# A change to a kernel

A Trainium2 kernel in raw Bass for eight cores. Each change is traced through the code before it is run; then its result is given, and at the end why.

## The inputs

From the reference program:

~~~python
kernel_name = 'mk_seq_postln_d1_jaxref_2048_572356'
def setup_inputs(seed: int = 0):
    np.random.seed(seed)
    _w = jnp.asarray
    def _L0_attn_setup():
        import jax, jax.numpy as jnp
        import numpy as np
        D_MODEL = 2048
        NHEAD = 16
        LN_EPS = 1e-05
        key = jax.random.key(seed)
        ks = jax.random.split(key, 6)
        scale = 1.0 / np.sqrt(D_MODEL)
        return {'x': jax.random.normal(ks[0], (4, 4096, D_MODEL), dtype=jnp.float32), 'Wq': jax.random.normal(ks[1], (D_MODEL, D_MODEL), dtype=jnp.float32) * scale, 'Wv': jax.random.normal(ks[2], (D_MODEL, D_MODEL), dtype=jnp.float32) * scale, 'Wg': jax.random.normal(ks[3], (D_MODEL, D_MODEL), dtype=jnp.float32) * scale, 'Wo': jax.random.normal(ks[4], (D_MODEL, D_MODEL), dtype=jnp.float32) * scale, 'beta': jnp.full((NHEAD,), -0.2, dtype=jnp.float32), 'ln_g': jnp.ones((D_MODEL,), dtype=jnp.float32), 'ln_b': jnp.zeros((D_MODEL,), dtype=jnp.float32)}
    _L0_attn_in = _L0_attn_setup()
    def _L0_ffn_setup():
        import jax, jax.numpy as jnp
        import numpy as np
        HIDDEN = 2048
        INTER = 8192
        BATCH, LOCAL_SEQ = (2, 4096)
        key = jax.random.key(seed)
        k1, k2, k3 = jax.random.split(key, 3)
        h_shard = jax.random.normal(k1, (BATCH, LOCAL_SEQ, HIDDEN), dtype=jnp.float32)
        w_gate_up = jax.random.normal(k2, (2 * INTER, HIDDEN), dtype=jnp.float32) * 0.02
        w_down = jax.random.normal(k3, (HIDDEN, INTER), dtype=jnp.float32) * 0.02
        return {'h_shard': h_shard, 'w_gate_up': w_gate_up, 'w_down': w_down}
    _L0_ffn_in = _L0_ffn_setup()
    _d = {
        "L0_attn_x": _L0_attn_in["x"],
        "L0_attn_Wq": _L0_attn_in["Wq"],
        "L0_attn_Wv": _L0_attn_in["Wv"],
        "L0_attn_Wg": _L0_attn_in["Wg"],
        "L0_attn_Wo": _L0_attn_in["Wo"],
        "L0_attn_beta": _L0_attn_in["beta"],
        "L0_attn_ln_g": _L0_attn_in["ln_g"],
        "L0_attn_ln_b": _L0_attn_in["ln_b"],
        "L0_ffn_w_gate_up": _L0_ffn_in["w_gate_up"],
        "L0_ffn_w_down": _L0_ffn_in["w_down"],
    }
    _x0 = _d["L0_attn_x"]
    _d["L0_attn_x"] = jax.random.normal(jax.random.fold_in(jax.random.key(seed), 1), (4, 2048, 2048), dtype=_x0.dtype)
    del _x0
    return _d
~~~

## The kernel

This version passes the check below. Parts that the changes do not touch are left out, as marked.

~~~python
import contextlib
import numpy as np
import concourse.bass as bass
import concourse.mybir as mybir
from concourse.bass_utils import run_bass_kernel_spmd
F32 = mybir.dt.float32
BF16 = mybir.dt.bfloat16
AF = mybir.ActivationFunctionType
ALU = mybir.AluOpType
AX = mybir.AxisListType
AP = bass.AP
D = 2048
TOK = 1024
INTER = 8192
H = 16
KT = D // 128
NCH = TOK // 128
NT = 512
NPAIR = INTER // 128
WP = 8
NW = NPAIR // WP
EPS = 1e-5
NPAN = 3 * KT - 4
RING = 8
GURING = 4
KB = 1024
def bank_of(g):
    return g if g < 8 else (g - 8) % 6
def panel_slot(i):
    return (4 + i) % RING
def panel_count(i):
    return (4 + i) // RING + (1 if panel_slot(i) >= 4 else 0)
def unit_of(u):
    return (u % 4, u // 4) if u < 8 else (u // 2, u % 2)
def pair_done(j):
    return 4 + j + 1 if j < 4 else 2 * j + 2
def build_program():
    nc = bass.Bass("TRN2", target_bir_lowering=False)
    dram = lambda n, sh: nc.dram_tensor(n, sh, F32, kind="ExternalInput").ap()
    x_t = dram("x_t", [128, KT * TOK])
    x_loc = dram("x_loc", [TOK, D])
    x_car = dram("x_car", [TOK, D])
    cflag = dram("cflag", [1, 1])
    wq0 = dram("wq0", [128, KT * 512])
    wpan = dram("wpan", [NPAN * 128, KT * 128])
    wo = dram("wo", [128, KT * D])
    wgu = dram("wgu", [NPAIR * 128, 2 * KT * 128])
    wd = dram("wd", [NW * 4 * 128, WP * 512])
    beta16 = dram("beta16", [1, H])
    lng_col = dram("lng_col", [128, KT])
    lnb_col = dram("lnb_col", [128, KT])
    out_loc = nc.dram_tensor("out_loc", [TOK, D], F32, kind="ExternalOutput").ap()
    es = contextlib.ExitStack()
    sem = lambda n: es.enter_context(nc.semaphore(n))
    small = lambda n, sh, dt: es.enter_context(nc.sbuf_tensor(n, sh, dt))
    arena = small("arena", [128, 192 * KB // 4], F32)
    base = nc.sbuf_base - 192 * KB
    RA, RB, RC, RD = base, base + 32 * KB, base + 64 * KB, base + 128 * KB
    at = lambda n, sh, dt, off: nc.alloc_sbuf_tensor_at(n, sh, dt, offset=off)
    act = at("act", [128, NCH * D], BF16, RA)
    xT = at("xT", [128, KT * TOK], BF16, RB)
    gu = at("gu", [128, GURING * 2 * D], BF16, RB)
    wo_s = at("wo_s", [128, KT * D], BF16, RC)
    xcar = at("xcar", [128, NCH * D], BF16, RC + 32 * KB)
    hbuf = at("hbuf", [128, 2 * WP * TOK], BF16, RC)
    wd_s = at("wd_s", [128, 4 * WP * 512], BF16, RC + 32 * KB)
    ring = at("ring", [128, RING * KT * 128], BF16, RD)
    gate = at("gate", [128, 8 * TOK], BF16, RD + 32 * KB)
    st = at("st", [128, TOK], F32, RD + 48 * KB)
    sq = at("sq", [128, TOK], F32, RD + 52 * KB)
    s1 = at("s1", [128, TOK], F32, RD + 56 * KB)
    s2 = at("s2", [128, TOK], F32, RD + 60 * KB)
    acc = at("acc", [128, NCH * D], F32, RD)
# ... lines 74 to 86 left out
    rcol = small("rcol", [128, NCH], F32)
# ... lines 88 to 90 left out
    epsc = small("epsc", [128, 1], F32)
# ... lines 92 to 98 left out
    P = [es.enter_context(nc.psum_tensor(f"p{i}", [128, 512], F32)) for i in range(8)]
    def act_k(k, n2=None):
        if n2 is None:
            return AP(act, k * 128, [[NCH * D, 128], [D, NCH], [1, 128]])
        return AP(act, n2 * 4 * D + k * 128, [[NCH * D, 128], [D, 4], [1, 128]])
    def as_chunks(t, width, off, n):
        return AP(t, off, [[width, 128], [128, n], [1, 128]])
    d_small = sem("d_small")
    d_st = [sem(f"d_st{i}") for i in range(9)]
    d_ring = [sem(f"d_ring{i}") for i in range(RING)]
    d_car, d_wo = sem("d_car"), sem("d_wo")
    d_xr = [sem(f"d_xr{i}") for i in range(NCH)]
    d_gu = [sem(f"d_gu{i}") for i in range(GURING)]
    d_wd = [sem(f"d_wd{i}") for i in range(5)]
    d_out = sem("d_out")
    s_grp, s_z, s_lst, s_wo = sem("s_grp"), sem("s_z"), sem("s_lst"), sem("s_wo")
    s_tr, s_gate, s_up, s_dn = sem("s_tr"), sem("s_gate"), sem("s_up"), sem("s_dn")
    s_iota, s_ident = sem("s_iota"), sem("s_ident")
    s_lam, s_ll, s_wexp, s_qev, s_col = sem("s_lam"), sem("s_ll"), sem("s_wexp"), sem("s_qev"), sem("s_col")
    s_sq, s_mu, s_std, s_aff, s_gsil = sem("s_sq"), sem("s_mu"), sem("s_std"), sem("s_aff"), sem("s_gsil")
    s_std2, s_xb, s_tev, s_fsil = sem("s_std2"), sem("s_xb"), sem("s_tev"), sem("s_fsil")
    s_fsq, s_fstd, s_on2 = sem("s_fsq"), sem("s_fstd"), sem("s_on2")
    s_x0, s_wmul, s_wred, s_e, s_scan = sem("s_x0"), sem("s_wmul"), sem("s_wred"), sem("s_e"), sem("s_scan")
    s_y, s_s1, s_s2, s_msq, s_var = sem("s_y"), sem("s_s1"), sem("s_s2"), sem("s_msq"), sem("s_var")
    s_rstd, s_ln1, s_ar, s_a, s_y2 = sem("s_rstd"), sem("s_ln1"), sem("s_ar"), sem("s_a"), sem("s_y2")
    s_wev, s_bn, s_mv, s_rs2, s_nm2 = sem("s_wev"), sem("s_bn"), sem("s_mv"), sem("s_rs2"), sem("s_nm2")
    s_accn, s_fh, s_dacc = sem("s_accn"), sem("s_fh"), sem("s_dacc")
    s_fsum, s_fmean, s_fvar = sem("s_fsum"), sem("s_fmean"), sem("s_fvar")
    s_frs, s_fnm, s_on1 = sem("s_frs"), sem("s_fnm"), sem("s_on1")
    PIECES = [(0, 1), (1, 2)] + [(k, k + 2) for k in range(2, KT, 2)]
    blk = es.enter_context(nc.Block())
    @blk.sync
    def _(sy):
        sy.dma_start(lam[:, :], AP(beta16.tensor, 0, [[0, 128], [1, H]])).then_inc(d_small, 16)
        sy.dma_start(cfl[:, :], AP(cflag.tensor, 0, [[0, 128], [1, 1]])).then_inc(d_small, 16)
        sy.dma_start(lng[:, :], lng_col).then_inc(d_small, 16)
        sy.dma_start(lnb[:, :], lnb_col).then_inc(d_small, 16)
        for ci in range(NCH):
            if ci < 4:
                sy.wait_ge(s_grp, 84 + 4 * ci)
            elif ci == 4:
                sy.wait_ge(s_y2, 12)
            elif ci == 5:
                sy.wait_ge(s_y2, 16)
            sy.dma_start(acc[:, ci * D:(ci + 1) * D],
                         x_loc[ci * 128:(ci + 1) * 128, :]).then_inc(d_xr[ci], 16)
        for ci in range(NCH):
            sy.wait_ge(s_on1, ci + 1)
            sy.dma_start(out_loc[ci * 128:(ci + 1) * 128, 0:D // 2],
                         acc[:, ci * D:ci * D + D // 2]).then_inc(d_out, 16)
            sy.wait_ge(s_on2, ci + 1)
            sy.dma_start(out_loc[ci * 128:(ci + 1) * 128, D // 2:D],
                         acc[:, ci * D + D // 2:(ci + 1) * D]).then_inc(d_out, 16)
        sy.wait_ge(d_out, 16 * 2 * NCH)
    @blk.gpsimd
    def _(g):
        def startup(i):
            k0, k1 = PIECES[i]
            g.dma_start(xT[:, k0 * TOK:k1 * TOK], x_t[:, k0 * TOK:k1 * TOK]).then_inc(d_st[i], 16)
            g.dma_start(ring[:, k0 * 512:k1 * 512], wq0[:, k0 * 512:k1 * 512]).then_inc(d_st[i], 16)
        def panel(i):
            s = panel_slot(i)
            if i >= 8:
                g.wait_ge(s_grp, 8 + 2 * (i - 8) + 2)
            elif i >= 4:
                g.wait_ge(s_grp, 8)
            g.dma_start(ring[:, s * D:(s + 1) * D],
                        wpan[i * 128:(i + 1) * 128, :]).then_inc(d_ring[s], 16)
        def carry(c):
            g.dma_start(xcar[:, c * D:(c + 1) * D],
                        x_car[c * 128:(c + 1) * 128, :]).then_inc(d_car, 16)
        startup(0)
        startup(1)
        g.iota(rcol[:, :], [[-128, NCH]], base=TOK - 1, channel_multiplier=-1,
               allow_small_or_imprecise_dtypes=True)
        g.memset(epsc[:, :], EPS).then_inc(s_iota, 1)
        for i in range(2, 9):
            startup(i)
        g.memset(ones[:, :], 1.0)
        g.memset(ident[:, :], 1.0).then_inc(s_iota, 1)
        g.wait_ge(s_iota, 2)
        g.affine_select(ident[:, :], ident[:, :], [[1, 128]], ALU.is_equal, 0.0,
                        base=0, channel_multiplier=-1).then_inc(s_ident, 1)
        for i in range(4):
            panel(i)
        for c in range(4):
            carry(c)
        panel(4)
        panel(5)
        for c in range(4, NCH):
            carry(c)
        for i in range(6, 12):
            panel(i)
        for i in range(12, NPAN):
            panel(i)
            if i % 2 == 0:
                k = (i - 12) // 2
                if k == 8:
                    g.wait_ge(s_z, 1)
                g.dma_start(wo_s[:, k * D:(k + 1) * D], wo[:, k * D:(k + 1) * D]).then_inc(d_wo, 16)
        g.wait_ge(s_grp, 96)
        for j in range(NPAIR):
            if j >= GURING:
                g.wait_ge(s_up, pair_done(j - GURING))
            g.dma_start(gu[:, (j % GURING) * 2 * D:(j % GURING + 1) * 2 * D],
                        wgu[j * 128:(j + 1) * 128, :]).then_inc(d_gu[j % GURING], 16)
            if j >= WP and j % 2 == 0:
                si = (j - WP) // 2
                if si == 0:
                    g.wait_ge(s_wo, 32)
                if si >= 4:
                    g.wait_ge(s_dn, 8 * (si - 4) + 8)
                g.dma_start(wd_s[:, (si % 4) * WP * 512:(si % 4 + 1) * WP * 512],
                            wd[si * 128:(si + 1) * 128, :]).then_inc(d_wd[si % 4], 16)
        for n in (0, 1, 3, 2):
            si = 4 * (NW - 1) + n
            if n < 3:
                g.wait_ge(s_dn, 8 * (si - 4) + 8)
                g.dma_start(wd_s[:, n * WP * 512:(n + 1) * WP * 512],
                            wd[si * 128:(si + 1) * 128, :]).then_inc(d_wd[n], 16)
            else:
                g.wait_ge(s_up, pair_done(60))
                g.dma_start(gu[:, 0:WP * 512],
                            wd[si * 128:(si + 1) * 128, :]).then_inc(d_wd[4], 16)
    @blk.tensor
    def _(t):
        for i, (k0, k1) in enumerate(PIECES):
            t.wait_ge(d_st[i], 32)
            for k in range(k0, k1):
                for g in range(8):
                    p, n2 = g // 2, g % 2
                    mm = t.matmul(P[g][:, :],
                                  ring[:, k * 512 + p * 128:k * 512 + (p + 1) * 128],
                                  xT[:, k * TOK + n2 * NT:k * TOK + (n2 + 1) * NT],
                                  start=(k == 0), stop=(k == KT - 1))
                    if k == KT - 1:
                        mm.then_inc(s_grp, 1)
        def panel_group(i, g, n2):
            s = panel_slot(i)
            for k in range(KT):
                mm = t.matmul(P[bank_of(g)][:, :],
                              ring[:, s * D + k * 128:s * D + (k + 1) * 128],
                              xT[:, k * TOK + n2 * NT:k * TOK + (n2 + 1) * NT],
                              start=(k == 0), stop=(k == KT - 1))
            mm.then_inc(s_grp, 1)
        def bank_free(g):
            old = g - 8 if g < 14 else g - 6
            if old < 32:
                t.wait_ge(s_qev, old + 1)
            elif old < 64:
                t.wait_ge(s_scan, 2 * ((old - 32) // 2) + (2 if old % 2 == 0 else 1))
            else:
                t.wait_ge(s_gsil, old - 64 + 1)
        for i in range(12):
            if i == 11:
                t.wait_ge(d_car, 16 * NCH)
                t.wait_ge(s_wred, 1)
                t.wait_ge(s_qev, 7)
                for dt in range(KT):
                    for c in range(NCH):
                        mm = t.matmul(P[6][:, dt * H:(dt + 1) * H],
                                      xcar[:, c * D + dt * 128:c * D + (dt + 1) * 128],
                                      wred[:, c * H:(c + 1) * H],
                                      start=(c == 0), stop=(c == NCH - 1))
                mm.then_inc(s_z, 1)
            t.wait_ge(d_ring[panel_slot(i)], 16 * panel_count(i))
            for n2 in range(2):
                g = 8 + 2 * i + n2
                bank_free(g)
                panel_group(i, g, n2)
        for h in range(H):
            i = 12 + h
            t.wait_ge(d_ring[panel_slot(i)], 16 * panel_count(i))
            for e in range(2):
                g = 32 + 2 * h + e
                bank_free(g)
                if e == 1:
                    t.wait_ge(s_col, h + 1)
                panel_group(i, g, 1 - e)
        for dt in range(KT):
            i = 28 + dt
            t.wait_ge(d_ring[panel_slot(i)], 16 * panel_count(i))
            for e in range(2):
                g = 64 + 2 * dt + e
                bank_free(g)
                if dt == 0 and e == 1:
                    t.wait_ge(s_col, H + 1)
                panel_group(i, g, 1 - e)
            if dt in (1, 2):
                f = dt - 1
                if f == 0:
                    t.wait_ge(s_iota, 2)
                    t.wait_ge(s_qev, 8)
                    t.wait_ge(s_e, 1)
                    t.wait_ge(s_s1, H)
                    t.wait_ge(s_s2, H - 1)
# ... lines 295 to 298 left out
                t.matmul(P[7][:, :], ones[:, :], s2[:, f * NT:(f + 1) * NT],
                         start=True, stop=True).then_inc(s_lst, 1)
        def wo_mm(ci, n, k):
            return t.matmul(P[(4 * ci + n) % 6][:, :],
                            act[:, ci * D + k * 128:ci * D + (k + 1) * 128],
                            wo_s[:, k * D + n * 512:k * D + (n + 1) * 512],
                            start=(k == 0), stop=(k == KT - 1))
        def transposes(c):
            for hf in range(2):
# ... lines 308 to 315 left out
                for j in range(8):
                    off = (c % 2) * D + (hf * 8 + j) * 128
                    mm = t.transpose(tb[:, j * 128:(j + 1) * 128], xb[:, off:off + 128], ident[:, :])
                mm.then_inc(s_tr, 1)
        t.wait_ge(d_wo, 16 * KT)
        for n in range(4):
            t.wait_ge(s_gsil, [29, 30, 31, 32][n])
            for k in range(KT - 1):
                t.wait_ge(s_y2, k + 1)
                wo_mm(0, n, k)
        t.wait_ge(s_y2, KT)
        for n in range(4):
            wo_mm(0, n, KT - 1).then_inc(s_wo, 1)
        for ci in range(1, NCH):
            for n in range(4):
                idx = 4 * ci + n
                if idx >= 6:
                    t.wait_ge(s_wev, idx - 5)
                for k in range(KT):
                    mm = wo_mm(ci, n, k)
                mm.then_inc(s_wo, 1)
            transposes(ci - 1)
        def unit(u):
# ... lines 339 to 350 left out
            for k in range(KT):
                mm = t.matmul(gb[:, :], gu[:, off + k * 128:off + (k + 1) * 128],
                              AP(act, n2 * 4 * D + k * 128, [[NCH * D, 128], [D, 4], [1, 128]]),
                              start=(k == 0), stop=(k == KT - 1))
            mm.then_inc(s_gate, 1)
            if u < 2:
                t.wait_ge(s_wev, 27 + u)
            else:
                t.wait_ge(s_fh, u - 1)
            for k in range(KT):
                mm = t.matmul(ub[:, :], gu[:, off + D + k * 128:off + D + (k + 1) * 128],
                              AP(act, n2 * 4 * D + k * 128, [[NCH * D, 128], [D, 4], [1, 128]]),
                              start=(k == 0), stop=(k == KT - 1))
            mm.then_inc(s_up, 1)
        def down_mm(w, q, ci, kk, rhs):
            hoff = (w % 2) * WP * TOK + kk * TOK + ci * 128
            return t.matmul(P[4 + q % 4][:, :], hbuf[:, hoff:hoff + 128], rhs,
                            start=(kk == 0), stop=(kk == WP - 1))
        for w in range(NW):
            for jj in range(WP):
# ... lines 371 to 377 left out
                for pc in range(4 * jj, 4 * jj + 4):
# ... lines 379 to 390 left out
                    for kk in range(WP):
                        off = n * WP * 512 + kk * 512
                        mm = down_mm(w - 1, q, ci, kk, wd_s[:, off:off + 512])
                    mm.then_inc(s_dn, 1)
        w = NW - 1
        def last_rhs(n, kk):
            if n == 3:
                return gu[:, kk * 512:(kk + 1) * 512]
            return wd_s[:, n * WP * 512 + kk * 512:n * WP * 512 + (kk + 1) * 512]
        for ci in range(NCH):
            for n in range(4):
                q = 32 * w + 4 * ci + n
                if ci == 0:
                    t.wait_ge(d_wd[4 if n == 3 else n], 16 if n == 3 else 16 * NW)
                if q == 32 * w:
                    t.wait_ge(s_fh, 16 * NW)
                t.wait_ge(s_dacc, q - 3)
                for kk in range(WP):
                    mm = down_mm(w, q, ci, kk, last_rhs(n, kk))
                mm.then_inc(s_dn, 1)
    @blk.scalar
    def _(sc):
        sc.wait_ge(d_small, 64)
        sc.activation(lam[:, :], lam[:, :], AF.Sigmoid).then_inc(s_lam, 1)
        sc.wait_ge(s_lam, 1)
        sc.activation(ll[:, :], lam[:, :], AF.Ln).then_inc(s_ll, 1)
        sc.wait_ge(s_wmul, 1)
        sc.activation(wr[:, :], wr[:, :], AF.Exp).then_inc(s_wexp, 1)
        for g in range(32):
            dt, n2 = g // 2, g % 2
            sc.wait_ge(s_grp, g + 1)
            sc.activation(act_k(dt, n2), as_chunks(P[bank_of(g)], 512, 0, 4), AF.Copy).then_inc(s_qev, 1)
        def column(h):
            if h == 0:
                sc.wait_ge(s_grp, 31)
                sc.wait_ge(s_e, 1)
            else:
                sc.wait_ge(s_grp, 32 + 2 * h)
            col = AP(xT, 0, [[KT * TOK, 128], [TOK, KT]])
            src = ecol[:, h * KT:(h + 1) * KT] if h < H else x0s[:, :]
            sc.activation(col, src, AF.Copy).then_inc(s_col, 1)
        def square(h):
            sc.wait_ge(s_y, h + 1)
            if h >= 2:
                sc.wait_ge(s_s2, h - 1)
            dst = s2 if h == 0 else sq
            sc.activation(as_chunks(dst, TOK, 0, NCH), act_k(h), AF.Square).then_inc(s_sq, 1)
        for h in range(H):
            column(h)
# ... lines 440 to 444 left out
        def silu(dt):
            for e in range(2):
                gi, n2 = 2 * dt + e, 1 - e
                if dt >= 8:
                    sc.wait_ge(s_y2, dt - 7)
                sc.wait_ge(s_grp, 64 + gi + 1)
                off = (dt % 8) * TOK + n2 * NT
                sc.activation(gate[:, off:off + NT], P[bank_of(64 + gi)][:, :],
                              AF.Silu).then_inc(s_gsil, 1)
        def mean_and_std(f):
            sl = slice(f * NT, (f + 1) * NT)
            sc.wait_ge(s_lst, f + 1)
            sc.activation(s1[:, sl], P[6][:, :], AF.Copy, scale=1.0 / D).then_inc(s_mu, 1)
            sc.wait_ge(s_var, f + 1)
            sc.activation(s2[:, sl], s2[:, sl], AF.Sqrt, bias=epsc[:, 0:1]).then_inc(s_std, 1)
        def affine(k):
            sc.wait_ge(s_a, k + 1)
            if k >= 2:
                sc.wait_ge(s_y2, k - 1)
            dst = st if k % 2 == 0 else sq
            sc.activation(dst[:, :], atmp[:, (k % 2) * TOK:(k % 2 + 1) * TOK], AF.Identity,
                          scale=lng[:, k:k + 1], bias=lnb[:, k:k + 1]).then_inc(s_aff, 1)
        sc.wait_ge(s_iota, 1)
        silu(0)
        silu(1)
# ... lines 470 to 477 left out
        def ln2(c):
            m = (c % 2) * 2
            sc.wait_ge(s_mv, c + 1)
            sc.activation(rn[:, m:m + 1], mv[:, m + 1:m + 2], AF.Sqrt,
                          bias=epsc[:, 0:1]).then_inc(s_std2, 1)
            sc.wait_ge(s_nm2, c + 1)
            if c >= 2:
                sc.wait_ge(s_tr, 2 * (c - 2) + 2)
            sc.activation(xb[:, (c % 2) * D:(c % 2 + 1) * D], acc[:, c * D:(c + 1) * D], AF.Identity,
                          scale=rn[:, m:m + 1], bias=rn[:, m + 1:m + 2]).then_inc(s_xb, 1)
        def transposed(c):
            for hf in range(2):
                sc.wait_ge(s_tr, 2 * c + hf + 1)
                sc.activation(act[:, c * D + hf * 1024:c * D + (hf + 1) * 1024],
                              P[6 + hf][:, :].bitcast(BF16), AF.Copy).then_inc(s_tev, 1)
        def ffn_silu(u):
            sc.wait_ge(s_gate, u + 1)
            if u >= 2:
                sc.wait_ge(s_fh, u - 1)
            sc.activation(sil[:, (u % 2) * NT:(u % 2 + 1) * NT], P[u % 2][:, :],
                          AF.Silu).then_inc(s_fsil, 1)
        for c in range(NCH):
            ln2(c)
            if c < NCH - 1:
                sc.wait_ge(s_wo, 4 * (c + 1))
                transposed(c)
        ffn_silu(0)
# ... lines 505 to 508 left out
        for ci in range(NCH):
# ... lines 510 to 521 left out
            sc.activation(fr[:, 2 * m:2 * m + 1], fv[:, m:m + 1], AF.Sqrt, scale=-1.0,
                          bias=epsc[:, 0:1]).then_inc(s_fstd, 1)
            sc.wait_ge(s_fnm, ci + 1)
            sl = slice(ci * D + D // 2, (ci + 1) * D)
            sc.activation(acc[:, sl], acc[:, sl], AF.Identity, scale=fr[:, 2 * m:2 * m + 1],
                          bias=fr[:, 2 * m + 1:2 * m + 2]).then_inc(s_on2, 1)
    @blk.vector
    def _(v):
        v.wait_ge(s_ll, 1)
        v.wait_ge(s_iota, 1)
        for c in range(NCH):
            op = v.tensor_scalar_mul(wr[:, c * H:(c + 1) * H], ll[:, :], rcol[:, c:c + 1])
        op.then_inc(s_wmul, 1)
        v.wait_ge(s_wexp, 1)
        v.tensor_scalar_mul(wred[:, :], wr[:, :], cfl[:, 0:1]).then_inc(s_wred, 1)
        for i in range(9):
            v.wait_ge(d_st[i], 32)
        v.tensor_copy(x0s[:, :], AP(xT, 0, [[KT * TOK, 128], [TOK, KT]])).then_inc(s_x0, 1)
        v.wait_ge(s_x0, 1)
        v.wait_ge(s_z, 1)
        for h in range(H):
            op = v.scalar_tensor_tensor(ecol[:, h * KT:(h + 1) * KT],
                                        AP(P[6], h, [[512, 128], [H, KT]]), lam[:, h:h + 1],
                                        x0s[:, :], ALU.mult, ALU.add)
        op.then_inc(s_e, 1)
        v.wait_ge(s_qev, 32)
        for h in range(H):
            decay = AP(lam, h, [[H, 128], [0, NT]])
            v.wait_ge(s_grp, 32 + 2 * h + 2)
            if h:
                v.wait_ge(s_y, h)
            v.tensor_tensor_scan(st[:, 0:NT], decay, P[bank_of(32 + 2 * h + 1)][:, :], 0.0,
                                 ALU.mult, ALU.add).then_inc(s_scan, 1)
            v.wait_ge(s_scan, 2 * h + 1)
            v.tensor_tensor_scan(st[:, NT:TOK], decay, P[bank_of(32 + 2 * h)][:, :],
                                 st[:, NT - 1:NT], ALU.mult, ALU.add).then_inc(s_scan, 1)
            v.wait_ge(s_scan, 2 * h + 2)
            v.tensor_mul(act_k(h), act_k(h), as_chunks(st, TOK, 0, NCH)).then_inc(s_y, 1)
            v.wait_ge(s_y, h + 1)
            if h == 0:
                v.tensor_copy(as_chunks(s1, TOK, 0, NCH), act_k(h)).then_inc(s_s1, 1)
            else:
                v.wait_ge(s_s1, h)
                v.tensor_add(as_chunks(s1, TOK, 0, NCH), as_chunks(s1, TOK, 0, NCH),
                             act_k(h)).then_inc(s_s1, 1)
            if h >= 2:
                v.wait_ge(s_sq, h)
# ... lines 569 to 574 left out
        for f in range(2):
            sl = slice(f * NT, (f + 1) * NT)
            v.wait_ge(s_mu, f + 1)
            v.tensor_mul(st[:, sl], s1[:, sl], s1[:, sl]).then_inc(s_msq, 1)
            v.wait_ge(s_msq, f + 1)
            v.scalar_tensor_tensor(s2[:, sl], P[7][:, :], 1.0 / D, st[:, sl],
                                   ALU.mult, ALU.subtract).then_inc(s_var, 1)
            v.wait_ge(s_std, f + 1)
            v.reciprocal(s2[:, sl], s2[:, sl]).then_inc(s_rstd, 1)
            v.wait_ge(s_rstd, f + 1)
            v.scalar_tensor_tensor(s1[:, sl], s1[:, sl], -1.0, s2[:, sl],
                                   ALU.mult, ALU.mult).then_inc(s_ln1, 1)
        v.wait_ge(s_ln1, 2)
        def normalise(k):
            if k >= 2:
                v.wait_ge(s_aff, k - 1)
            a = as_chunks(atmp, 2 * TOK, (k % 2) * TOK, NCH)
            v.tensor_mul(a, act_k(k), as_chunks(s2, TOK, 0, NCH)).then_inc(s_ar, 1)
            v.wait_ge(s_ar, k + 1)
            v.tensor_add(a, a, as_chunks(s1, TOK, 0, NCH)).then_inc(s_a, 1)
        normalise(0)
        for k in range(KT):
            if k + 1 < KT:
                normalise(k + 1)
            v.wait_ge(s_aff, k + 1)
            v.wait_ge(s_gsil, 2 * k + 2)
            src = st if k % 2 == 0 else sq
            v.tensor_mul(act_k(k), as_chunks(src, TOK, 0, NCH),
                         as_chunks(gate, 8 * TOK, (k % 8) * TOK, NCH)).then_inc(s_y2, 1)
        for ci in range(NCH):
            m = ci % 2
            v.wait_ge(d_xr[ci], 16)
            for n in range(4):
                idx = 4 * ci + n
                sl = acc[:, ci * D + n * 512:ci * D + (n + 1) * 512]
                v.wait_ge(s_wo, idx + 1)
                v.tensor_add(sl, P[idx % 6][:, :], sl).then_inc(s_wev, 1)
                v.wait_ge(s_wev, idx + 1)
                v.bn_stats(bns[:, m * 24 + n * 6:m * 24 + n * 6 + 6], sl).then_inc(s_bn, 1)
            v.wait_ge(s_bn, 4 * ci + 4)
            if ci >= 2:
# ... lines 616 to 624 left out
            v.tensor_scalar(acc[:, ci * D:(ci + 1) * D], acc[:, ci * D:(ci + 1) * D],
                            rn[:, 2 * m:2 * m + 1], rn[:, 2 * m + 1:2 * m + 2],
                            ALU.mult, ALU.add).then_inc(s_accn, 1)
        def down_sum(q, old, ci, n, **kw):
            sl = acc[:, ci * D + n * 512:ci * D + (n + 1) * 512]
            v.wait_ge(s_dn, q + 1)
            if q < 32:
                v.wait_ge(s_accn, NCH)
            else:
                v.wait_ge(s_dacc, old + 1)
            if kw:
                v.scalar_tensor_tensor(sl, P[4 + q % 4][:, :], 1.0, sl, ALU.mult, ALU.add,
                                       **kw).then_inc(s_dacc, 1)
            else:
                v.tensor_add(sl, sl, P[4 + q % 4][:, :]).then_inc(s_dacc, 1)
        for w in range(NW):
            for jj in range(WP):
                for e in range(2):
# ... lines 643 to 646 left out
                    if u == 0:
                        v.wait_ge(s_wo, 32)
                    v.wait_ge(s_up, u + 1)
                    v.wait_ge(s_fsil, u + 1)
# ... lines 651 to 658 left out
        for ci in range(NCH):
# ... lines 660 to 686 left out
_NC_CACHE = {}
def _get_nc():
    if "nc" not in _NC_CACHE:
        _NC_CACHE["nc"] = build_program()
    return _NC_CACHE["nc"]
def _panels(w, width):
    K, N = w.shape
    return w.reshape(K // 128, 128, N // width, width).transpose(2, 1, 0, 3).reshape(
        (N // width) * 128, (K // 128) * width)
def make_in_maps(x, wq, wv, wg, wo, wgu_t, wd_t, beta, lng, lnb):
    wq0 = np.ascontiguousarray(_panels(wq[:, 0:512], 512))
    wpan = np.ascontiguousarray(np.concatenate(
        [_panels(wq[:, 512:], 128), _panels(wv, 128), _panels(wg, 128)], axis=0))
    wo_p = np.ascontiguousarray(wo.reshape(KT, 128, D).transpose(1, 0, 2).reshape(128, KT * D))
    gate_p = _panels(wgu_t[:, 0:INTER], 128)
    up_p = _panels(wgu_t[:, INTER:], 128)
    wgu = np.ascontiguousarray(np.concatenate([gate_p, up_p], axis=1))
    wd = np.ascontiguousarray(
        wd_t.reshape(NW, WP, 128, 4, 512).transpose(0, 3, 2, 1, 4).reshape(NW * 4 * 128, WP * 512))
    in_maps = []
    for core in range(8):
        b, half = core // 2, core % 2
        xl = np.ascontiguousarray(x[b, half * TOK:(half + 1) * TOK])
        in_maps.append({
            "x_loc": xl,
            "x_t": np.ascontiguousarray(xl.reshape(TOK, KT, 128).transpose(2, 1, 0).reshape(128, KT * TOK)),
            "x_car": np.ascontiguousarray(x[b, 0:TOK]),
            "cflag": np.array([[1.0 if half == 1 else 0.0]], dtype=np.float32),
            "wq0": wq0, "wpan": wpan, "wo": wo_p, "wgu": wgu, "wd": wd,
            "beta16": beta, "lng_col": lng, "lnb_col": lnb,
        })
    return in_maps
def kernel(L0_attn_x, L0_attn_Wq, L0_attn_Wv, L0_attn_Wg, L0_attn_Wo,
           L0_attn_beta, L0_attn_ln_g, L0_attn_ln_b,
           L0_ffn_w_gate_up, L0_ffn_w_down):
    B, S, _ = L0_attn_x.shape
# ... lines 723 to 731 left out
    for core in range(8):
# ... lines 733 to 736 left out
~~~

## The check

Each version is built for the chip and then run in the instruction-level simulator with its race detector on. The run must end, and the outputs must be finite and agree with the reference within bounds. A version can fail by a data race, a semaphore race, a deadlock, NaN or inf, wrong values, a read of memory that it has not written, or a refusal by the build. The simulator fills memory that was never written with NaN and refuses most reads of bytes that still belong to an earlier tile.

## Change 1, to the kernel above

~~~diff
--- before.py
+++ after.py
@@ -20,16 +20,20 @@
 WP = 8
 NW = NPAIR // WP
 EPS = 1e-5
-NPAN = 3 * KT - 4
+NPAN = 3 * KT - 8
 RING = 8
 GURING = 4
 KB = 1024
+BLOCKS = [(0, 3), (3, 8), (8, 16)]
+SIDE0 = [[(0, 1), (1, 3)], [(3, 5), (5, 7), (7, 8)], [(8, 10), (10, 12), (12, 14), (14, 15), (15, 16)]]
+def sum_count(b, side, g):
+    return g // 2 + 1 + 4 * side if b == 0 else 8 + 16 * (b - 1) + 8 * side + g + 1
 def bank_of(g):
-    return g if g < 8 else (g - 8) % 6
+    return g % 6
 def panel_slot(i):
-    return (4 + i) % RING
+    return i % RING
 def panel_count(i):
-    return (4 + i) // RING + (1 if panel_slot(i) >= 4 else 0)
+    return i // RING + 1
 def unit_of(u):
     return (u % 4, u // 4) if u < 8 else (u // 2, u % 2)
 def pair_done(j):
@@ -42,6 +46,7 @@
     x_car = dram("x_car", [TOK, D])
     cflag = dram("cflag", [1, 1])
     wq0 = dram("wq0", [128, KT * 512])
+    wq1 = dram("wq1", [128, KT * 512])
     wpan = dram("wpan", [NPAN * 128, KT * 128])
     wo = dram("wo", [128, KT * D])
     wgu = dram("wgu", [NPAIR * 128, 2 * KT * 128])
@@ -65,6 +70,7 @@
     hbuf = at("hbuf", [128, 2 * WP * TOK], BF16, RC)
     wd_s = at("wd_s", [128, 4 * WP * 512], BF16, RC + 32 * KB)
     ring = at("ring", [128, RING * KT * 128], BF16, RD)
+    part = at("part", [128, 16 * NT], F32, RD + 32 * KB)
     gate = at("gate", [128, 8 * TOK], BF16, RD + 32 * KB)
     st = at("st", [128, TOK], F32, RD + 48 * KB)
     sq = at("sq", [128, TOK], F32, RD + 52 * KB)
@@ -104,20 +110,23 @@
     def as_chunks(t, width, off, n):
         return AP(t, off, [[width, 128], [128, n], [1, 128]])
     d_small = sem("d_small")
-    d_st = [sem(f"d_st{i}") for i in range(9)]
+    d_st = [[sem(f"d_st{b}_{i}") for i in range(len(p))] for b, p in enumerate(SIDE0)]
+    d_w1 = [sem(f"d_w1_{b}") for b in range(3)]
     d_ring = [sem(f"d_ring{i}") for i in range(RING)]
     d_car, d_wo = sem("d_car"), sem("d_wo")
     d_xr = [sem(f"d_xr{i}") for i in range(NCH)]
     d_gu = [sem(f"d_gu{i}") for i in range(GURING)]
     d_wd = [sem(f"d_wd{i}") for i in range(5)]
     d_out = sem("d_out")
-    s_grp, s_z, s_lst, s_wo = sem("s_grp"), sem("s_z"), sem("s_lst"), sem("s_wo")
+    s_st, s_grp, s_z, s_lst, s_wo = sem("s_st"), sem("s_grp"), sem("s_z"), sem("s_lst"), sem("s_wo")
     s_tr, s_gate, s_up, s_dn = sem("s_tr"), sem("s_gate"), sem("s_up"), sem("s_dn")
     s_iota, s_ident = sem("s_iota"), sem("s_ident")
+    s_pact = sem("s_pact")
     s_lam, s_ll, s_wexp, s_qev, s_col = sem("s_lam"), sem("s_ll"), sem("s_wexp"), sem("s_qev"), sem("s_col")
     s_sq, s_mu, s_std, s_aff, s_gsil = sem("s_sq"), sem("s_mu"), sem("s_std"), sem("s_aff"), sem("s_gsil")
     s_std2, s_xb, s_tev, s_fsil = sem("s_std2"), sem("s_xb"), sem("s_tev"), sem("s_fsil")
     s_fsq, s_fstd, s_on2 = sem("s_fsq"), sem("s_fstd"), sem("s_on2")
+    s_pdve = sem("s_pdve")
     s_x0, s_wmul, s_wred, s_e, s_scan = sem("s_x0"), sem("s_wmul"), sem("s_wred"), sem("s_e"), sem("s_scan")
     s_y, s_s1, s_s2, s_msq, s_var = sem("s_y"), sem("s_s1"), sem("s_s2"), sem("s_msq"), sem("s_var")
     s_rstd, s_ln1, s_ar, s_a, s_y2 = sem("s_rstd"), sem("s_ln1"), sem("s_ar"), sem("s_a"), sem("s_y2")
@@ -125,7 +134,6 @@
     s_accn, s_fh, s_dacc = sem("s_accn"), sem("s_fh"), sem("s_dacc")
     s_fsum, s_fmean, s_fvar = sem("s_fsum"), sem("s_fmean"), sem("s_fvar")
     s_frs, s_fnm, s_on1 = sem("s_frs"), sem("s_fnm"), sem("s_on1")
-    PIECES = [(0, 1), (1, 2)] + [(k, k + 2) for k in range(2, KT, 2)]
     blk = es.enter_context(nc.Block())
     @blk.sync
     def _(sy):
@@ -135,7 +143,7 @@
         sy.dma_start(lnb[:, :], lnb_col).then_inc(d_small, 16)
         for ci in range(NCH):
             if ci < 4:
-                sy.wait_ge(s_grp, 84 + 4 * ci)
+                sy.wait_ge(s_grp, 68 + 4 * ci)
             elif ci == 4:
                 sy.wait_ge(s_y2, 12)
             elif ci == 5:
@@ -152,28 +160,34 @@
         sy.wait_ge(d_out, 16 * 2 * NCH)
     @blk.gpsimd
     def _(g):
-        def startup(i):
-            k0, k1 = PIECES[i]
-            g.dma_start(xT[:, k0 * TOK:k1 * TOK], x_t[:, k0 * TOK:k1 * TOK]).then_inc(d_st[i], 16)
-            g.dma_start(ring[:, k0 * 512:k1 * 512], wq0[:, k0 * 512:k1 * 512]).then_inc(d_st[i], 16)
+        def startup(b, i):
+            k0, k1 = SIDE0[b][i]
+            g.dma_start(xT[:, k0 * TOK:k1 * TOK], x_t[:, k0 * TOK:k1 * TOK]).then_inc(d_st[b][i], 16)
+            g.dma_start(ring[:, k0 * 512:k1 * 512], wq0[:, k0 * 512:k1 * 512]).then_inc(d_st[b][i], 16)
+        def other_side(b):
+            k0, k1 = BLOCKS[b]
+            off = KT * 512
+            g.dma_start(ring[:, off + k0 * 512:off + k1 * 512],
+                        wq1[:, k0 * 512:k1 * 512]).then_inc(d_w1[b], 16)
         def panel(i):
             s = panel_slot(i)
             if i >= 8:
-                g.wait_ge(s_grp, 8 + 2 * (i - 8) + 2)
-            elif i >= 4:
-                g.wait_ge(s_grp, 8)
+                g.wait_ge(s_grp, 2 * (i - 8) + 2)
+            else:
+                g.wait_ge(s_st, 40 if i < 4 else 48)
             g.dma_start(ring[:, s * D:(s + 1) * D],
                         wpan[i * 128:(i + 1) * 128, :]).then_inc(d_ring[s], 16)
         def carry(c):
             g.dma_start(xcar[:, c * D:(c + 1) * D],
                         x_car[c * 128:(c + 1) * 128, :]).then_inc(d_car, 16)
-        startup(0)
-        startup(1)
-        g.iota(rcol[:, :], [[-128, NCH]], base=TOK - 1, channel_multiplier=-1,
-               allow_small_or_imprecise_dtypes=True)
-        g.memset(epsc[:, :], EPS).then_inc(s_iota, 1)
-        for i in range(2, 9):
-            startup(i)
+        for b in range(3):
+            for i in range(len(SIDE0[b])):
+                startup(b, i)
+            other_side(b)
+            if b == 0:
+                g.iota(rcol[:, :], [[-128, NCH]], base=TOK - 1, channel_multiplier=-1,
+                       allow_small_or_imprecise_dtypes=True)
+                g.memset(epsc[:, :], EPS).then_inc(s_iota, 1)
         g.memset(ones[:, :], 1.0)
         g.memset(ident[:, :], 1.0).then_inc(s_iota, 1)
         g.wait_ge(s_iota, 2)
@@ -183,20 +197,18 @@
             panel(i)
         for c in range(4):
             carry(c)
-        panel(4)
-        panel(5)
+        for i in range(4, 8):
+            panel(i)
         for c in range(4, NCH):
             carry(c)
-        for i in range(6, 12):
-            panel(i)
-        for i in range(12, NPAN):
+        for i in range(8, NPAN):
             panel(i)
             if i % 2 == 0:
-                k = (i - 12) // 2
+                k = (i - 8) // 2
                 if k == 8:
                     g.wait_ge(s_z, 1)
                 g.dma_start(wo_s[:, k * D:(k + 1) * D], wo[:, k * D:(k + 1) * D]).then_inc(d_wo, 16)
-        g.wait_ge(s_grp, 96)
+        g.wait_ge(s_grp, 80)
         for j in range(NPAIR):
             if j >= GURING:
                 g.wait_ge(s_up, pair_done(j - GURING))
@@ -222,17 +234,36 @@
                             wd[si * 128:(si + 1) * 128, :]).then_inc(d_wd[4], 16)
     @blk.tensor
     def _(t):
-        for i, (k0, k1) in enumerate(PIECES):
-            t.wait_ge(d_st[i], 32)
-            for k in range(k0, k1):
-                for g in range(8):
-                    p, n2 = g // 2, g % 2
-                    mm = t.matmul(P[g][:, :],
-                                  ring[:, k * 512 + p * 128:k * 512 + (p + 1) * 128],
-                                  xT[:, k * TOK + n2 * NT:k * TOK + (n2 + 1) * NT],
-                                  start=(k == 0), stop=(k == KT - 1))
-                    if k == KT - 1:
-                        mm.then_inc(s_grp, 1)
+        def startup_mm(b, side, g, k):
+            p, n2 = g // 2, g % 2
+            off = side * KT * 512 + k * 512 + p * 128
+            return t.matmul(P[g][:, :], ring[:, off:off + 128],
+                            xT[:, k * TOK + n2 * NT:k * TOK + (n2 + 1) * NT],
+                            start=(k == BLOCKS[b][0]), stop=(k == BLOCKS[b][1] - 1))
+        def startup_bank(b, side, g):
+            if side == 0 and b == 0:
+                return
+            b0, side0 = (b, 0) if side else (b - 1, 1)
+            if b0 == 0 and g % 2:
+                t.wait_ge(s_pact, g // 2 + 1 + 4 * side0)
+            else:
+                t.wait_ge(s_pdve, sum_count(b0, side0, g))
+        for b in range(3):
+            for i, (k0, k1) in enumerate(SIDE0[b]):
+                t.wait_ge(d_st[b][i], 32)
+                for k in range(k0, k1):
+                    for g in range(8):
+                        if k == BLOCKS[b][0]:
+                            startup_bank(b, 0, g)
+                        mm = startup_mm(b, 0, g, k)
+                        if k == BLOCKS[b][1] - 1:
+                            mm.then_inc(s_st, 1)
+            t.wait_ge(d_w1[b], 16)
+            for g in range(8):
+                startup_bank(b, 1, g)
+                for k in range(BLOCKS[b][0], BLOCKS[b][1]):
+                    mm = startup_mm(b, 1, g, k)
+                mm.then_inc(s_st, 1)
         def panel_group(i, g, n2):
             s = panel_slot(i)
             for k in range(KT):
@@ -242,18 +273,20 @@
                               start=(k == 0), stop=(k == KT - 1))
             mm.then_inc(s_grp, 1)
         def bank_free(g):
-            old = g - 8 if g < 14 else g - 6
-            if old < 32:
+            old = g - 6
+            if old < 0:
+                t.wait_ge(s_pdve, sum_count(2, 1, g))
+            elif old < 16:
                 t.wait_ge(s_qev, old + 1)
-            elif old < 64:
-                t.wait_ge(s_scan, 2 * ((old - 32) // 2) + (2 if old % 2 == 0 else 1))
-            else:
-                t.wait_ge(s_gsil, old - 64 + 1)
-        for i in range(12):
-            if i == 11:
+            elif old < 48:
+                t.wait_ge(s_scan, 2 * ((old - 16) // 2) + (2 if old % 2 == 0 else 1))
+            else:
+                t.wait_ge(s_gsil, old - 48 + 1)
+        for i in range(8):
+            if i == 7:
                 t.wait_ge(d_car, 16 * NCH)
                 t.wait_ge(s_wred, 1)
-                t.wait_ge(s_qev, 7)
+                t.wait_ge(s_pdve, sum_count(2, 1, 6))
                 for dt in range(KT):
                     for c in range(NCH):
                         mm = t.matmul(P[6][:, dt * H:(dt + 1) * H],
@@ -263,23 +296,23 @@
                 mm.then_inc(s_z, 1)
             t.wait_ge(d_ring[panel_slot(i)], 16 * panel_count(i))
             for n2 in range(2):
-                g = 8 + 2 * i + n2
+                g = 2 * i + n2
                 bank_free(g)
                 panel_group(i, g, n2)
         for h in range(H):
-            i = 12 + h
+            i = 8 + h
             t.wait_ge(d_ring[panel_slot(i)], 16 * panel_count(i))
             for e in range(2):
-                g = 32 + 2 * h + e
+                g = 16 + 2 * h + e
                 bank_free(g)
                 if e == 1:
                     t.wait_ge(s_col, h + 1)
                 panel_group(i, g, 1 - e)
         for dt in range(KT):
-            i = 28 + dt
+            i = 24 + dt
             t.wait_ge(d_ring[panel_slot(i)], 16 * panel_count(i))
             for e in range(2):
-                g = 64 + 2 * dt + e
+                g = 48 + 2 * dt + e
                 bank_free(g)
                 if dt == 0 and e == 1:
                     t.wait_ge(s_col, H + 1)
@@ -288,7 +321,7 @@
                 f = dt - 1
                 if f == 0:
                     t.wait_ge(s_iota, 2)
-                    t.wait_ge(s_qev, 8)
+                    t.wait_ge(s_pdve, sum_count(2, 1, 7))
                     t.wait_ge(s_e, 1)
                     t.wait_ge(s_s1, H)
                     t.wait_ge(s_s2, H - 1)
@@ -319,7 +352,7 @@
                 mm.then_inc(s_tr, 1)
         t.wait_ge(d_wo, 16 * KT)
         for n in range(4):
-            t.wait_ge(s_gsil, [29, 30, 31, 32][n])
+            t.wait_ge(s_gsil, [31, 32, 27, 28][n])
             for k in range(KT - 1):
                 t.wait_ge(s_y2, k + 1)
                 wo_mm(0, n, k)
@@ -414,18 +447,23 @@
         sc.activation(lam[:, :], lam[:, :], AF.Sigmoid).then_inc(s_lam, 1)
         sc.wait_ge(s_lam, 1)
         sc.activation(ll[:, :], lam[:, :], AF.Ln).then_inc(s_ll, 1)
+        for side in range(2):
+            for g in range(1, 8, 2):
+                sc.wait_ge(s_st, 8 * side + g + 1)
+                sc.activation(part[:, (8 * side + g) * NT:(8 * side + g + 1) * NT], P[g][:, :],
+                              AF.Copy).then_inc(s_pact, 1)
         sc.wait_ge(s_wmul, 1)
         sc.activation(wr[:, :], wr[:, :], AF.Exp).then_inc(s_wexp, 1)
-        for g in range(32):
-            dt, n2 = g // 2, g % 2
+        for g in range(16):
+            dt, n2 = 8 + g // 2, g % 2
             sc.wait_ge(s_grp, g + 1)
             sc.activation(act_k(dt, n2), as_chunks(P[bank_of(g)], 512, 0, 4), AF.Copy).then_inc(s_qev, 1)
         def column(h):
             if h == 0:
-                sc.wait_ge(s_grp, 31)
+                sc.wait_ge(s_grp, 15)
                 sc.wait_ge(s_e, 1)
             else:
-                sc.wait_ge(s_grp, 32 + 2 * h)
+                sc.wait_ge(s_grp, 16 + 2 * h)
             col = AP(xT, 0, [[KT * TOK, 128], [TOK, KT]])
             src = ecol[:, h * KT:(h + 1) * KT] if h < H else x0s[:, :]
             sc.activation(col, src, AF.Copy).then_inc(s_col, 1)
@@ -447,9 +485,9 @@
                 gi, n2 = 2 * dt + e, 1 - e
                 if dt >= 8:
                     sc.wait_ge(s_y2, dt - 7)
-                sc.wait_ge(s_grp, 64 + gi + 1)
+                sc.wait_ge(s_grp, 48 + gi + 1)
                 off = (dt % 8) * TOK + n2 * NT
-                sc.activation(gate[:, off:off + NT], P[bank_of(64 + gi)][:, :],
+                sc.activation(gate[:, off:off + NT], P[bank_of(48 + gi)][:, :],
                               AF.Silu).then_inc(s_gsil, 1)
         def mean_and_std(f):
             sl = slice(f * NT, (f + 1) * NT)
@@ -527,6 +565,11 @@
                           bias=fr[:, 2 * m + 1:2 * m + 2]).then_inc(s_on2, 1)
     @blk.vector
     def _(v):
+        for side in range(2):
+            for g in range(0, 8, 2):
+                v.wait_ge(s_st, 8 * side + g + 1)
+                v.tensor_copy(part[:, (8 * side + g) * NT:(8 * side + g + 1) * NT],
+                              P[g][:, :]).then_inc(s_pdve, 1)
         v.wait_ge(s_ll, 1)
         v.wait_ge(s_iota, 1)
         for c in range(NCH):
@@ -534,8 +577,25 @@
         op.then_inc(s_wmul, 1)
         v.wait_ge(s_wexp, 1)
         v.tensor_scalar_mul(wred[:, :], wr[:, :], cfl[:, 0:1]).then_inc(s_wred, 1)
-        for i in range(9):
-            v.wait_ge(d_st[i], 32)
+        for b in range(1, 3):
+            for side in range(2):
+                for g in range(8):
+                    idx = 8 * side + g
+                    sl = part[:, idx * NT:(idx + 1) * NT]
+                    v.wait_ge(s_st, 16 * b + idx + 1)
+                    if b == 1:
+                        if g % 2:
+                            v.wait_ge(s_pact, 4 * side + g // 2 + 1)
+                        else:
+                            v.wait_ge(s_pdve, sum_count(0, side, g))
+                        v.tensor_add(sl, P[g][:, :], sl).then_inc(s_pdve, 1)
+                    else:
+                        v.wait_ge(s_pdve, sum_count(1, side, g))
+                        v.tensor_add(act_k(4 * side + g // 2, g % 2), as_chunks(P[g], NT, 0, 4),
+                                     as_chunks(part, 16 * NT, idx * NT, 4)).then_inc(s_pdve, 1)
+        for d in d_st:
+            for piece in d:
+                v.wait_ge(piece, 32)
         v.tensor_copy(x0s[:, :], AP(xT, 0, [[KT * TOK, 128], [TOK, KT]])).then_inc(s_x0, 1)
         v.wait_ge(s_x0, 1)
         v.wait_ge(s_z, 1)
@@ -544,16 +604,17 @@
                                         AP(P[6], h, [[512, 128], [H, KT]]), lam[:, h:h + 1],
                                         x0s[:, :], ALU.mult, ALU.add)
         op.then_inc(s_e, 1)
-        v.wait_ge(s_qev, 32)
+        v.wait_ge(s_qev, 16)
+        v.wait_ge(s_pdve, sum_count(2, 1, 7))
         for h in range(H):
             decay = AP(lam, h, [[H, 128], [0, NT]])
-            v.wait_ge(s_grp, 32 + 2 * h + 2)
+            v.wait_ge(s_grp, 16 + 2 * h + 2)
             if h:
                 v.wait_ge(s_y, h)
-            v.tensor_tensor_scan(st[:, 0:NT], decay, P[bank_of(32 + 2 * h + 1)][:, :], 0.0,
+            v.tensor_tensor_scan(st[:, 0:NT], decay, P[bank_of(16 + 2 * h + 1)][:, :], 0.0,
                                  ALU.mult, ALU.add).then_inc(s_scan, 1)
             v.wait_ge(s_scan, 2 * h + 1)
-            v.tensor_tensor_scan(st[:, NT:TOK], decay, P[bank_of(32 + 2 * h)][:, :],
+            v.tensor_tensor_scan(st[:, NT:TOK], decay, P[bank_of(16 + 2 * h)][:, :],
                                  st[:, NT - 1:NT], ALU.mult, ALU.add).then_inc(s_scan, 1)
             v.wait_ge(s_scan, 2 * h + 2)
             v.tensor_mul(act_k(h), act_k(h), as_chunks(st, TOK, 0, NCH)).then_inc(s_y, 1)
@@ -695,8 +756,9 @@
         (N // width) * 128, (K // 128) * width)
 def make_in_maps(x, wq, wv, wg, wo, wgu_t, wd_t, beta, lng, lnb):
     wq0 = np.ascontiguousarray(_panels(wq[:, 0:512], 512))
+    wq1 = np.ascontiguousarray(_panels(wq[:, 512:1024], 512))
     wpan = np.ascontiguousarray(np.concatenate(
-        [_panels(wq[:, 512:], 128), _panels(wv, 128), _panels(wg, 128)], axis=0))
+        [_panels(wq[:, 1024:], 128), _panels(wv, 128), _panels(wg, 128)], axis=0))
     wo_p = np.ascontiguousarray(wo.reshape(KT, 128, D).transpose(1, 0, 2).reshape(128, KT * D))
     gate_p = _panels(wgu_t[:, 0:INTER], 128)
     up_p = _panels(wgu_t[:, INTER:], 128)
@@ -712,7 +774,7 @@
             "x_t": np.ascontiguousarray(xl.reshape(TOK, KT, 128).transpose(2, 1, 0).reshape(128, KT * TOK)),
             "x_car": np.ascontiguousarray(x[b, 0:TOK]),
             "cflag": np.array([[1.0 if half == 1 else 0.0]], dtype=np.float32),
-            "wq0": wq0, "wpan": wpan, "wo": wo_p, "wgu": wgu, "wd": wd,
+            "wq0": wq0, "wq1": wq1, "wpan": wpan, "wo": wo_p, "wgu": wgu, "wd": wd,
             "beta16": beta, "lng_col": lng, "lnb_col": lnb,
         })
     return in_maps
~~~

### Trace

1. The hunks in order.
 - Constants: `NPAN` becomes 40; `BLOCKS`, `SIDE0` and `sum_count` are new; `bank_of` is `g % 6`; `panel_slot` is `i % 8`; `panel_count` is `i // 8 + 1`.
 - DRAM `wq1` is new. `part` is fp32, 16 x 512, at RD+32 KB, over `gate`, `st`, `sq`, `s1`, `s2`.
 - Semaphores `d_st[b][i]`, `d_w1`, `s_st`, `s_pact`, `s_pdve`.
 - Sync waits `68 + 4 * ci`.
 - GpSimd: startup loads in three blocks, panel waits, `wo` index, final `s_grp` wait of 80.
 - Tensor: blocked startup, `startup_bank`, `bank_free`, renumbered groups, waits for banks 6 and 7, first `wo_mm` waits.
 - Scalar: odd-bank copies to `part`; `s_qev` covers 16 groups; shifted `s_grp` waits.
 - Vector: even-bank copies, sums for blocks 1 and 2, waits before the scans.
 - Host: `wq1`, and `wpan` from column 1024.

2. Startup counts of `s_st`. Each side of each block increments once for g = 0..7, on the last k for side 0 and after the group for side 1. Thus block 0 gives 1..16, block 1 gives 17..32, block 2 gives 33..48. Vector waits `16 * b + idx + 1`: b=1, idx=0 gives 17; b=2, idx=15 gives 48. `SIDE0` pieces end at 3, 8 and 16, so the increment on `BLOCKS[b][1] - 1` occurs in every block. Only TensorE increments it, and its matmuls complete in order by the Trainium skill's TensorE page.

3. Values of `s_pdve`. Vector makes 8 copies (1..8), then 16 sums (9..24), then 16 sums (25..40). `sum_count(0,1,6)` = 3+1+4 = 8; `sum_count(1,0,0)` = 9; `sum_count(1,1,7)` = 24; `sum_count(2,0,0)` = 25; `sum_count(2,1,7)` = 40. These match the loop order. `s_pact` gives 1..4 for side 0 and 5..8 for side 1, matching `g // 2 + 1 + 4 * side0`.

4. Could a startup matmul restart a bank before its evacuation? b=0 side 1 g=3 waits `s_pact` 2, the side 0 copy of bank 3. b=1 side 0 g=2 waits `s_pdve` 6, the side 1 copy of bank 2. b=1 side 1 g=0 waits 9; b=2 side 0 g=7 waits 24; b=2 side 1 g=7 waits 32. The side 0 wait is placed at `k == BLOCKS[b][0]`, ahead of the first write. Each bank reuse has its own reader's completion.

5. Is any partial read or overwritten unordered? Odd slots come from ScalarE; the b=1 sum waits `s_pact`. Even slots and the b=2 reads wait `s_pdve`, so the same-engine read after write has an explicit semaphore. Each sum takes one PSUM operand and one SBUF operand, which is legal on VectorE.

6. Shapes. `as_chunks(P[g], NT, 0, 4)` is 128 x 4 x 128, `as_chunks(part, 16 * NT, idx * NT, 4)` is the same, and `act_k(4 * side + g // 2, g % 2)` also. Side 1 g=7 writes act column block 7, tokens 512..1023. `part` takes 16*512*4 = 32768 bytes, ending at RD+64 KB, inside the arena. Slots 0..7 lie on `gate`; slots 8..15 lie on `st` through `s2`.

7. Could `st`, `sq`, `s1`, `s2` or `gate` be reused early? The first scan follows `v.wait_ge(s_pdve, sum_count(2, 1, 7))`. `square(0)` waits `s_y` 1, behind that scan. `silu(0)` waits `s_grp` 49; group 48 waits on scans of group 42, again behind the 40. The old ScalarE writes were absorbed by VectorE through `s_pact` 8. The aliasing is ordered.

8. Ring. `wq0` fills 8192 elements, slots 0..3; `wq1` fills slots 4..7 at `KT * 512`. Panels 0..3 wait `s_st` 40, the end of block 2 side 0; panels 4..7 wait 48. Panel 8 waits `s_grp` 2, the two groups of panel 0; panel 39 waits 64, after panel 31's groups. The consumer of panel 8 waits `d_ring[0]` 32, and panel 39 waits `d_ring[7]` 80; both agree with their loads.

9. Panel groups number 16 + 32 + 32 = 80, matching the wait before `gu` overwrites `xT`. `bank_free`: g=0 waits `s_pdve` 33, g=5 waits 38, g=6 waits `s_qev` 1, g=22 waits `s_scan` 2 (group 16, the second scan), g=23 waits 1, g=54 waits `s_gsil` 1, g=79 waits 26 (group 73). All match the readers' order.

10. Banks 6 and 7. The carry matmuls wait 39, the last sum of bank 6. The statistics matmul on bank 7 waits 40. Part of the statistics code is left out; it carries no changed line. The ecol read keeps `s_z`, and the later bank 6 write keeps `s_e`.

11. Column overwrite of `xT`. `column(0)` waits `s_grp` 15, so group 14, the last Q group with n2=0, is done; group 15 reads tokens 512 and up. `column(h)` waits 16+2h, covering the e=1 group of h-1. The `x0s` copy now comes after the sums, yet still precedes `s_e`, which `column(0)` awaits. It still waits 32 on all ten `d_st` semaphores.

12. Does the longer prologue make a cycle? ScalarE's eight odd copies precede the Exp; they need `s_st` 16. TensorE reaches 16 with only the side 0 evacuations, and VectorE makes its eight copies before waiting on `s_ll` or `s_wexp`. `s_ll` is incremented before ScalarE's copies. The iota is queued after block 0 loads with no wait before it. Then Exp releases VectorE to the b=1 sums, and TensorE's wait at 9 is met. No cycle.

13. Carry at `i == 7` needs `d_car` 128. All carries are issued before panel 8, the first one needing `s_grp`; the earlier panel waits need only `s_st` 48. `s_wred` precedes the block sums. The `wo` load k=8 falls at i=24, behind `s_z`; i even from 8 to 38 gives 16 loads, so `d_wo` reaches 256.

14. Residual loads. `acc` chunk ci covers ring slots 2ci and 2ci+1, last held by panels 32+2ci and 33+2ci. Their last group makes the count 68+4ci. Chunks 4 and up sit behind `s_y2`, later than all `part` accesses.

15. First `wo_mm`: bank 0 was last used by group 78 (silu 31), bank 1 by 79 (32), bank 2 by 74 (27), bank 3 by 75 (28). The list `[31, 32, 27, 28]` agrees; banks 4 and 5 need 29 and 30, covered by 32.

16. Host and values. `wq1` holds columns 512..1023, matching blocks 4..7; `wpan` begins with 8 Q panels, matching `dt = 8 + g // 2`, then V at panel 8 and G at panel 24. Three fp32 partial sums replace one PSUM chain, a rounding-level difference. Seven more semaphores leave roughly a hundred, below the 256 on the core, of which some are reserved.

17. Weighing: no fault was found in the printed code. The riskiest new access is `part` over the scan and gate buffers; `v.wait_ge(s_pdve, sum_count(2, 1, 7))` closes it ahead of every later user. The left-out lines are unchanged and remain a small uncertainty. The forecast is a pass.

Verdict before the run: it passes the check (chance of passing: 90 in 100).

### Result

The version passed the check. It also gave the right result on a Trainium2 chip.

## Why change 1 passed

A near version failed with a data race:

~~~text
PsumBankConflict: PSUM bank conflict (core 0): Activation READ(p0) and the earlier PE WRITE(p0) both use PSUM bank 0, partitions 0-31, and nothing orders them: the earlier instruction is PE instruction #1671 and engine Activation is only synchronized with PE instructions through #1652.
Prior Instruction I-2314 :  PE Matmult out=[dt.float32@p0_set:[[512, 128], [1, 512]]] in=[dt.bfloat16@wo_s_46_set+4096:[[32768, 128], [1, 512]], dt.bfloat16@act_43_set+256:[[16384, 128], [1, 128]]] start_tensor_calc=False stop_tensor_calc=False tile_size=(128, 128) tile_position=(0, 0) 
[cut]
~~~

From that version to this one:

~~~diff
--- before.py
+++ after.py
@@ -353,5 +353,5 @@
         t.wait_ge(d_wo, 16 * KT)
         for n in range(4):
-            t.wait_ge(s_gsil, [29, 30, 31, 32][n])
+            t.wait_ge(s_gsil, [31, 32, 27, 28][n])
             for k in range(KT - 1):
                 t.wait_ge(s_y2, k + 1)
~~~

The easiest place to break is the hand-over of banks 0 to 3 from the gate groups to the first output projection. `bank_of` is now `g % 6` and gate groups are 48 to 79. Group 78 therefore uses bank 0 and is evacuated by the 31st silu; group 79 uses bank 1 (32nd), 74 bank 2 (27th) and 75 bank 3 (28th). `t.wait_ge(s_gsil, [31, 32, 27, 28][n])` waits for exactly those reads before `wo_mm(0, n, k)` writes `P[n]`.

The near version kept `[29, 30, 31, 32]`, right for the old numbering, where group 92 was the last user of bank 0. Its message names an Activation read of p0 and a PE matmul into p0. The operand offsets 4096 and 256 both give k = 2, and 4096 also gives n = 0. At a count of 29 the 31st silu need not have read group 78, and the `s_y2` wait of 3 for k = 2 implies only `s_gsil` 10. The reader is likely that silu. The rule comes from the message and the Trainium skill's PSUM page: accesses by two engines to one bank and quadrant must be ordered.

The startup reuse is held by `startup_bank`, and `part` by `v.wait_ge(s_pdve, sum_count(2, 1, 7))` before the scans. Damage on a chip from the near version was not run.

The trace in hindsight. Step 15 decided it: it recomputed the last silu for each of banks 0 to 3 and obtained `[31, 32, 27, 28]`, the very list the near version lacked. Steps 4, 7 and 9 close other bank and buffer reuses, and their counts recompute correctly. Step 10 rested partly on left-out statistics lines, and the pass settles that doubt for this version. The last step named `part` as the riskiest access, while the near failure lay in step 15's wait.

To carry over. When groups are renumbered and the bank mapping changes, recompute every literal semaphore count at the hand-over to the next phase from the last reader of each bank, even where the list's length and range still look right.
